# A change to a kernel

A Trainium2 kernel in raw Bass. Each change is traced through the code before it is run; then its result is given, and at the end why.

## The inputs

From the reference program:

~~~python
kernel_name = 'mk_xattn_ffn_d1_seqx_r8_6a6c9f'
~~~

The reference program's inputs, by name, type and shape:

~~~text
x: float32 [16, 256, 128]
ctx_1024: float32 [16, 1601, 128]
mask_BxS2_ik0: int32 [16, 1601]
L0_xattn_Wq: float32 [128, 128]
L0_xattn_bq: float32 [128]
L0_xattn_Wk: float32 [128, 128]
L0_xattn_bk: float32 [128]
L0_xattn_Wv: float32 [128, 128]
L0_xattn_bv: float32 [128]
L0_ffn_norm_scale: float32 [128]
L0_ffn_w_router: float32 [8, 128]
L0_ffn_w_up: float32 [8, 512, 128]
L0_ffn_w_down: float32 [8, 128, 256]
~~~

## The kernel

This version passes the check below. Parts that the changes do not touch are left out, as marked.

~~~python
from contextlib import ExitStack
import concourse.bass as bass
from concourse import mybir
F32 = mybir.dt.float32
F32R = mybir.dt.float32r
I32 = mybir.dt.int32
U32 = mybir.dt.uint32
ALU = mybir.AluOpType
ACT = mybir.ActivationFunctionType
AX = mybir.AxisListType
P = 128
LN_EPS = 1e-5
# ... lines 13 to 16 left out
BANK = 512
def wait(eng, sem, value):
    if not isinstance(value, int) or value > 0:
        eng.wait_ge(sem, value)
def xattn_moe(nc, x, ctx_rows, ctx_cols, mask, wq_t, wk_t, wv, bq, bk, bv, norm_scale, w_router_t,
              w_up_t, w_down_t, out):
    B, SQ, D = x.shape
    SK = ctx_rows.shape[1]
    E, _, H2 = w_up_t.shape
    H = H2 // 2
    QT = SQ // P
    UNITS = B * QT
    SCORE_CHUNKS = 4
    CW = -(-SK // SCORE_CHUNKS)
    CW += CW % 2
    SKE = SCORE_CHUNKS * CW
    TOK = B * SQ
    KT = -(-SK // P)
    TAIL = SK - (KT - 1) * P
    GROUPS = -(-KT // 4)
# ... lines 37 to 39 left out
    PAIRS = B // 2
    RING = 4
    TOP_K = 2
    FIRST_UNITS = UNITS * 3 // 4
# ... lines 44 to 50 left out
    W = D + 2
    KEPT = 8
# ... lines 53 to 67 left out
    x_tiles = x.rearrange("b (p t) d -> b p t d", t=QT)
# ... lines 69 to 74 left out
    with st:
# ... lines 76 to 85 left out
        wv_sb = sb("wv_sb", [P, D])
# ... lines 87 to 96 left out
        ident = sb("ident", [P, P])
# ... lines 98 to 101 left out
        x_in = sb("x_in", [P, 2, QT, D])
# ... lines 103 to 119 left out
        probs_t = attention[:, SKE + 2 * SK:SKE + 2 * SK + KT * P]
# ... lines 121 to 127 left out
        o_t = sb("o_t", [P, 2, P])
# ... lines 129 to 131 left out
        ve2 = sb("ve2", [P, 2])
# ... lines 133 to 139 left out
        xnt = sb("xnt", [P, 2, P])
# ... lines 141 to 143 left out
        sdiff = sb("sdiff", [P, 1])
        e2 = sb("e2", [P, 2, 1])
# ... lines 146 to 149 left out
        kept = sb("kept", [P, KEPT, TOP_K, W])
# ... lines 151 to 155 left out
        before = sb("before", [P, P])
# ... lines 157 to 188 left out
        ps = st.enter_context(nc.psum_tensor("ps", [P, 8, BANK], F32))
        ps_scores = ps[:, 0:SCORE_CHUNKS, 0:CW]
        ps_turn = ps[:, 4:6, :]
        ps_o = ps[:, 6, :]
        ps_misc = ps[:, 7, :]
        RANK = 384
# ... lines 195 to 201 left out
        s_x = [sem(f"x_loaded{j}") for j in range(2)]
# ... lines 203 to 205 left out
        s_ctxt_low = sem("ctxt_low")
# ... lines 207 to 217 left out
        s_xb = sem("x_plus_bv_ready")
# ... lines 219 to 225 left out
        s_scores = sem("scores_ready")
        s_turned = sem("probs_turned")
        s_pv = sem("pv_done")
        s_attn = sem("attn_ready")
# ... lines 230 to 232 left out
        s_rt = sem("rt_ready")
        s_logits = sem("logits_ready")
# ... lines 235 to 240 left out
        s_pt_act = sem("probs_t_by_act")
        s_ot = sem("o_t_ready")
        s_xtc = sem("xt_copied")
        s_wqkc = sem("query_key_product_copied")
        s_rtc = sem("rt_copied")
        s_e2 = sem("e2_ready")
# ... lines 247 to 253 left out
        s_max = sem("max_done")
# ... lines 255 to 257 left out
        s_gtc = sem("gt_split")
# ... lines 259 to 263 left out
        s_st1 = sem("ln1_stats")
        s_mv1 = sem("ln1_moments")
        s_ve1 = sem("ln1_var_eps")
        s_rs1 = sem("ln1_rstd")
        s_xn1 = sem("xn1_ready")
        s_st2 = sem("ln2_stats")
        s_mv2 = sem("ln2_moments")
        s_ve2 = sem("ln2_var_eps")
        s_rs2 = sem("ln2_rstd")
        s_coef = sem("ln2_coefficients_ready")
        s_mm = sem("minus_mean_ready")
        s_xn2 = sem("xn2_ready")
        s_lg = sem("logits_read")
        s_top = sem("top_ready")
        s_sd = sem("sdiff_ready")
# ... lines 279 to 281 left out
        s_gates = sem("gates_ready")
# ... lines 283 to 288 left out
        s_spot = sem("spots_marked")
# ... lines 290 to 294 left out
        def is_unit(u):
            return not isinstance(u, int) or 0 <= u < UNITS
        def is_block(m):
            return not isinstance(m, int) or 0 <= m < NB
        def run(eng, slot, before_steps, step):
            for u in range(UNITS - 1):
                slot(u // 4, u % 4)
            before_steps()
            for m in range(NB + 3):
                step(m)
                if m in LATE_SLOTS:
                    u = UNITS - 1 + LATE_SLOTS.index(m)
                    slot(u // 4, u % 4)
        def sent(eng, m):
            if m >= 0:
# ... lines 310 to 326 stand in the diff
                sp.dma_start(ctx_sb[0:TAIL, j, KT - 1], ctx_rows[b][(KT - 1) * P:SK]).then_inc(s_ctx[j], 16)
            def load_expert(e):
                wait(sp, s_wup_low, e)
                sp.dma_start(wup_in[:].unsqueeze(1), w_up_t[bass.ds(e, 1)].rearrange("e d h -> d e h")).then_inc(s_wup, 16)
                sp.dma_start(wdn_sb[:, bass.ds(e, 1)],
                             w_down_t[bass.ds(e, 1)].rearrange("e (c p) d -> p e c d", p=P)).then_inc(s_wdn, 16)
# ... lines 333 to 338 stand in the diff
                sp.dma_start(dst, src).then_inc(s_consts, 16)
            load(0, 1)
            load_expert(0)
            for b in range(2, B):
# ... lines 343 to 356 left out
            def scattered(units):
                for r in range(KEPT):
                    sp.wait_ge(s_scat[r], 16 * TOP_K * len(range(r, units, KEPT)))
# ... lines 360 to 373 left out
            def load_parts(u, n):
# ... lines 375 to 378 left out
                if u == 0:
                    sp.wait_ge(s_exp, UNITS)
                    sp.wait_ge(s_pv, UNITS)
# ... lines 382 to 389 left out
            for m in range(NB):
# ... lines 391 to 394 left out
                if 0 <= n < FIRST_UNITS // CH:
# ... lines 396 to 398 left out
            for u in range(FIRST_UNITS, UNITS, CH):
                load_parts(u, CH)
            for n in range(STORED_EARLY, UNITS // CH):
                store(n)
            sp.wait_ge(s_stored, 16 * UNITS // CH)
        N_CONSTS = 4 * 16
        @block.gpsimd
        def _(pool):
            def make_xb(i, j):
                b = 2 * i + j
                pool.wait_ge(s_x[j], 16 * (i + 1))
                wait(pool, s_base, QT * (b - 1))
                wait(pool, s_xn2, QT * (b - 1))
                for t in range(QT):
                    last = pool.tensor_tensor(x1[:, 2 * j + t], x_in[:, j, t], bv_rows[:], ALU.add)
                last.then_inc(s_xb, 1)
            def rstd_of_x(i, j):
# ... lines 416 to 430 stand in the diff
                    pool.wait_ge(s_ve2, u)
                    wait(pool, s_xn2, u - 2)
                    wait(pool, s_base, u - 2)
                    pool.tensor_tensor(rstd2[:, j], ve2[:], minus_half[:], ALU.pow).then_inc(s_rs2, 1)
                    pool.wait_ge(s_rs2, u)
# ... lines 436 to 438 left out
            def count_batch(b):
# ... lines 440 to 448 left out
            def name_results(b):
                r = 2 * b % KEPT
                pool.wait_ge(s_xn2, 2 * b + 2)
                pool.iota(kept[:, r:r + 2, :, D].bitcast(I32), pattern=[[TOP_K, 2], [1, TOP_K]], base=2 * b * TOP_K,
                          channel_multiplier=TOP_K * UNITS).then_inc(s_ids, 1)
            def scatter(n):
                u, c = n // TOP_K, n % TOP_K
                b = u // 2
                if n % (2 * TOP_K) == 0:
                    pool.wait_ge(s_place, b + 1)
                    pool.wait_ge(s_ids, b + 1)
                    pool.wait_ge(s_gates, u + 2)
                pool.indirect_dma_start(rows_in, bass.IndirectOffsetOnAxis(ap=place[:, c, u:u + 1], axis=0),
                                        kept[:, u % KEPT, c], None).then_inc(s_scat[u % KEPT], 16)
# ... lines 463 to 465 left out
            pool.memset(ident[:], 0.0).then_inc(s_pool, 1)
# ... lines 467 to 483 left out
            pool.iota(limit_i[:], pattern=[[REGION, E], [P, UNITS]], base=0, channel_multiplier=0).then_inc(s_tables, 1)
# ... lines 485 to 491 left out
            pool.iota(filler[:, :, D].bitcast(I32), pattern=[[P, FILLS]], base=TOP_K * TOK,
# ... lines 493 to 500 left out
            pool.tensor_copy(regions[:], regions_i[:]).then_inc(s_tables, 1)
            pool.wait_ge(s_tables, 14)
            pool.tensor_copy(before_r[:], before[:]).then_inc(s_tables, 1)
# ... lines 504 to 521 stand in the diff
                                        blk_y[:, m % YR], None).then_inc(s_sent[m % XR], 16)
            for u in range(UNITS - 1):
                slot(u)
            for u, m in enumerate(LATE_SLOTS):
                if m < 3:
                    slot(UNITS - 1 + u)
            for m in range(NB):
# ... lines 529 to 537 stand in the diff
                send_result(m)
        @block.scalar
        def _(act):
            act.wait_ge(s_pool, 3)
            act.activation(warm[:], minus_half[:, 0:1], ACT.Exp)
# ... lines 543 to 545 left out
            def prep_xt(i, j):
                b = 2 * i + j
                act.wait_ge(s_xt, b + 1)
                wait(act, s_gt, b)
                act.activation(xt_sb[:], ps_misc[:, 0:SQ], ACT.Copy).then_inc(s_xtc, 1)
            def norm_unit(u):
                act.wait_ge(s_coef, u + 1)
                if u >= KEPT:
                    act.wait_ge(s_scat[u % KEPT], 16 * TOP_K * (u // KEPT))
                act.activation(kept[:, u % KEPT, :, 0:D], x1[:, u % RING:u % RING + 1].broadcast_to([P, TOP_K, D]),
                               ACT.Identity, bias=shift2[:, u % 2, 1:2], scale=rstd2[:, u % 2, 1:2]).then_inc(s_xn2, 1)
            def add_skip(u):
                act.activation(base_all[:, u], x1[:, u % RING], ACT.Identity, bias=shift2[:, u % 2, 0:1],
                               scale=scale2[:, u % 2]).then_inc(s_base, 1)
            def exp_unit(i, k):
                u = 4 * i + k
                act.wait_ge(s_ebias, u + 1)
                wait(act, s_turned, GROUPS * (u - 1))
# ... lines 564 to 602 stand in the diff
                wait(act, s_scores, QT * (b - 1))
                act.activation(ctxt_high[:, j, 0:SK], ctxt_in[:], ACT.Copy).then_inc(s_ctxt_high, 1)
            def split_up_weights(e):
                act.wait_ge(s_wup, 16 * (e + 1))
                if e == 0:
                    act.wait_ge(s_consts, N_CONSTS)
                act.activation(wup_high[:, bass.ds(e, 1)], wup_in[:].unsqueeze(1), ACT.Copy,
                               scale=norm_col[:]).then_inc(s_wup_high, 1)
            prep_xt(0, 0)
            split_ctxt(0, 0)
            exp_unit(0, 0)
            split_ctxt(0, 1)
            def block_xt(m):
                act.wait_ge(s_bxt, m + 1)
                wait(act, s_up, m - 1)
                act.activation(xt_high[:, m % 2], ps[:, 0, 0:P], ACT.Copy).then_inc(s_xt_high, 1)
            def step(m):
# ... lines 620 to 625 left out
                if is_block(m - 2):
                    act.wait_ge(s_ht, m - 1)
                    wait(act, s_down, m - 3)
                    act.activation(hid_t[:, m % 2], ps[:, 4 + m % 2, 0:HC * P], ACT.Copy).then_inc(s_htc, 1)
# ... lines 630 to 637 left out
        def _(dve):
            def take_waits(n):
                dve.memset(spare[:, n:n + 1], 0.0)
            def ln1_stats(i, j):
                dve.wait_ge(s_x[j], 16 * (i + 1))
                for t in range(QT):
                    last = dve.bn_stats(st1[:, t], x_in[:, j, t])
                last.then_inc(s_st1, 1)
            def ln1_moments(i, j):
                dve.wait_ge(s_st1, 2 * i + j + 1)
                take_waits(0)
                for t in range(QT):
                    last = dve.bn_aggr(mv1[:, t], st1[:, t])
                last.then_inc(s_mv1, 1)
            def ln1_var(i, j):
                dve.wait_ge(s_mv1, 2 * i + j + 1)
                dve.tensor_scalar(ve1[:], mv1[:, :, 1], LN_EPS, None, ALU.add).then_inc(s_ve1, 1)
            def ln1_norm(i, j):
                b = 2 * i + j
                dve.wait_ge(s_rs1, b + 1)
                wait(dve, s_xt, b - 1)
                for t in range(QT):
# ... lines 660 to 670 stand in the diff
            def query_bias(i, j):
                b = 2 * i + j
                dve.wait_ge(s_xn1, b + 1)
                wait(dve, s_ebias, QT * (b - 1))
                take_waits(5)
                for t in range(QT):
                    last = dve.tensor_tensor_reduce(out=xn1_wqbk[:, t], in0=xn1[:, j, t], in1=wqbk_rows[:], scale=1.0, scalar=0.0,
                                                    op0=ALU.mult, op1=ALU.add, accum_out=qbk[:, j, t:t + 1])
                last.then_inc(s_qbk, 1)
            def maximum(i, k):
                u = 4 * i + k
                j = k // 2
                dve.wait_ge(s_scores, u + 1)
# ... lines 684 to 686 left out
                dve.tensor_tensor_reduce(out=scores.rearrange("p (c w) -> p c w", c=SCORE_CHUNKS), in0=ps_scores,
                                         in1=mbias[:, j].rearrange("p (c w) -> p c w", c=SCORE_CHUNKS), scale=1.0,
                                         scalar=LOWEST, op0=ALU.add, op1=ALU.max,
                                         accum_out=smax[:, k:k + 1]).then_inc(s_max, 1)
            def bias_sum(i, k):
                u = 4 * i + k
                j = k // 2
                dve.wait_ge(s_max, u + 1)
                dve.wait_ge(s_qbk, 2 * i + j + 1)
                dve.tensor_scalar(smax2[:, k:k + 1], smax[:, k:k + 1], qbk[:, j, k % 2:k % 2 + 1], -SCALE, ALU.add,
                                  ALU.mult).then_inc(s_max2, 1)
            def bias(i, k):
                u = 4 * i + k
                dve.wait_ge(s_max2, u + 1)
                dve.scalar_tensor_tensor(ebias[:, k:k + 1], qbk[:, k // 2, k % 2:k % 2 + 1], SCALE, smax2[:, k:k + 1],
                                         ALU.mult, ALU.add).then_inc(s_ebias, 1)
            def post_sum(i, kk):
                u = 4 * i + kk
                r = kk % RING
                dve.wait_ge(s_exp, u + 1)
                dve.reciprocal(rsum[:, r:r + 1], esum[:, r:r + 1]).then_inc(s_rsum, 1)
            def post(i, kk):
                u = 4 * i + kk
                r = kk % RING
                dve.wait_ge(s_rsum, u + 1)
                dve.wait_ge(s_attn, u + 1)
                dve.wait_ge(s_xb, (2 * i + kk // 2 + 1))
                dve.scalar_tensor_tensor(x1[:, r], ps_o[:, 0:D], rsum[:, r:r + 1], x1[:, r], ALU.mult,
                                         ALU.add).then_inc(s_x1, 1)
            def ln2_stats(i, kk):
                u = 4 * i + kk
                dve.wait_ge(s_x1, u + 1)
                dve.bn_stats(st2[:], x1[:, kk % RING]).then_inc(s_st2, 1)
            def ln2_moments(i, kk):
                dve.wait_ge(s_st2, 4 * i + kk + 1)
                wait(dve, s_mm, 4 * i + kk)
                take_waits(2)
                dve.bn_aggr(mv2[:], st2[:]).then_inc(s_mv2, 1)
            def ln2_var(i, kk):
                u = 4 * i + kk
                dve.wait_ge(s_mv2, u + 1)
                if u == 0:
                    dve.wait_ge(s_moment_consts, 4)
                dve.scalar_tensor_tensor(ve2[:], ve_mul[:], mv2[:, 1:2], ve_add[:], ALU.mult, ALU.add).then_inc(s_ve2, 1)
                wait(dve, s_coef, u)
                dve.tensor_scalar(minus_mean[:], mv2[:, 0:1], -1.0, None, ALU.mult).then_inc(s_mm, 1)
            def best(i, kk):
                dve.wait_ge(s_logits, 4 * i + kk + 1)
                take_waits(3)
                dve.max(top[:], ps_misc[:, 0:E]).then_inc(s_top, 1)
            def best_index(i, kk):
                dve.wait_ge(s_top, 4 * i + kk + 1)
                take_waits(4)
                dve.max_index(top_i[:], top[:], ps_misc[:, 0:E]).then_inc(s_lg, 1)
            def best_difference(i, kk):
                wait(dve, s_e2, 4 * i + kk)
                dve.tensor_tensor(sdiff[:], top[:, 1:2], top[:, 0:1], ALU.subtract).then_inc(s_sd, 1)
            def best_number(i, kk):
                dve.wait_ge(s_lg, 4 * i + kk + 1)
                dve.tensor_copy(top_f[:, kk % 2], top_i[:, 0:2]).then_inc(s_topf, 1)
            def unit_gates(i, kk):
                return kept[:, (4 * i + kk) % KEPT, :, D + 1]
            def gates_sum(i, kk):
                dve.wait_ge(s_e2, 4 * i + kk + 1)
                dve.tensor_scalar(den[:], e2[:, kk % 2], 1.0, None, ALU.add).then_inc(s_den, 1)
            def gates_hot(i, kk):
                u = 4 * i + kk
                dve.wait_ge(s_topf, u + 1)
                dve.tensor_tensor(hot[:, :, u], iota_f[:].unsqueeze(1).broadcast_to([P, TOP_K, E]),
                                  top_f[:, kk % 2].unsqueeze(2).broadcast_to([P, TOP_K, E]), ALU.is_equal).then_inc(s_hot, 1)
            def gates_first(i, kk):
                dve.wait_ge(s_den, 4 * i + kk + 1)
                dve.wait_ge(s_xn2, 4 * i + kk + 1)
                dve.reciprocal(unit_gates(i, kk)[:, 0:1], den[:]).then_inc(s_w1, 1)
            def gates_second(i, kk):
                dve.wait_ge(s_w1, 4 * i + kk + 1)
                w = unit_gates(i, kk)
                dve.tensor_tensor(w[:, 1:2], w[:, 0:1], e2[:, kk % 2], ALU.mult).then_inc(s_gates, 1)
            def split_ctxt(i, j):
                b = 2 * i + j
                dve.wait_ge(s_ctxt_high, b + 1)
                wait(dve, s_scores, QT * (b - 1))
                dve.tensor_tensor(ctxt_low[:, j, 0:SK], ctxt_in[:], ctxt_high[:, j, 0:SK].bitcast(F32),
                                  ALU.subtract).then_inc(s_ctxt_low, 1)
            def split_up_weights(e):
                dve.wait_ge(s_wup_high, e + 1)
                dve.scalar_tensor_tensor(wup_low[:, bass.ds(e, 1)], wup_in[:].unsqueeze(1), norm_col[:],
                                         wup_high[:, bass.ds(e, 1)].bitcast(F32), ALU.mult, ALU.subtract).then_inc(s_wup_low, 1)
            def last_probs_t(i, k):
                u = 4 * i + k
                dve.wait_ge(s_turned, GROUPS * (u + 1))
# ... lines 778 to 853 stand in the diff
            def ln1(i, j):
                ln1_stats(i, j)
                ln1_moments(i, j)
                ln1_var(i, j)
                ln1_norm(i, j)
            dve.wait_ge(s_wqk, 1)
            dve.tensor_copy(wqk_sb[:], ps_misc[:, 0:D])
            dve.tensor_copy(wqbk_rows[:], ps_misc[:, D:2 * D + 1])
# ... lines 862 to 868 stand in the diff
            maximum(0, 0)
            bias_sum(0, 0)
            bias(0, 0)
            ln1(0, 1)
# ... lines 873 to 879 left out
            def find_places(b):
                us = slice(2 * b, 2 * b + 2)
                dve.wait_ge(s_rank, b + 1)
                if 2 * b + 2 in (FIRST_UNITS, UNITS):
                    g = 0 if 2 * b + 2 == FIRST_UNITS else 1
                    then(dve.tensor_copy(ends_f[:, g], ps_misc[:, RANK + 2 * E:RANK + 3 * E]))
                spots = ps_misc[:, RANK:RANK + 2 * E].rearrange("p (u e) -> p u e", u=2)
                dve.tensor_tensor(spot_k[:], hot[:, :, us], spots.unsqueeze(1).broadcast_to([P, TOP_K, 2, E]),
                                  ALU.mult).then_inc(s_spot, 1)
                dve.wait_ge(s_spot, b + 1)
# ... lines 890 to 903 left out
            def table_full():
                dve.wait_ge(s_tables, 15)
                then(reach(0, ends_f[:, 0], FIRST_UNITS, 1, ALU.is_ge))
                then(reach(1, ends_f[:, 0], FIRST_UNITS, 0, ALU.is_gt))
                dve.tensor_copy(starts[:, E:SEGMENTS].rearrange("p (a e) -> p a e", e=E), reached[:, 0:2])
                dve.tensor_tensor(segments[:, E:2 * E], reached[:, 1], reached[:, 0], ALU.subtract)
                then(dve.tensor_copy(segments[:, 0:E], reached[:, 0]))
                order_segments(E)
# ... lines 912 to 942 left out
            def sum_choices(n):
                if n == 0:
                    dve.wait_ge(s_base, UNITS)
# ... lines 946 to 953 left out
            def step(m):
# ... lines 955 to 964 left out
                if m == LAST_RANK + 1:
                    find_places(B - 1)
# ... lines 967 to 975 left out
            run(dve, slot, lambda: split_block(0), step)
            for n in range(SUMMED_EARLY, 2 * (UNITS // CH)):
                (sum_choices, add_base)[n % 2](n // 2)
        @block.tensor
        def _(pe):
# ... lines 981 to 990 stand in the diff
                last.then_inc(s_xt, 1)
            def prep_gt(i, j):
# ... lines 993 to 1010 stand in the diff
                    pe.wait_ge(s_exp, u + 1)
                if g < 2:
                    wait(pe, *((s_pt_act, 3 * u) if g == 0 else (s_pt_dve, u)))
                else:
                    pe.wait_ge(s_pt_act, 3 * u + g - 1)
                for t in range(4 * g, min(4 * g + 4, KT)):
                    n = batch_part(t)
                    last = pe.transpose(ps_turn[0:n, g % 2, (t - 4 * g) * P:(t - 4 * g + 1) * P],
                                        probs[:, k % 2, t * P:t * P + n], ident[:])
                last.then_inc(s_turned, 1)
            def times_ctx(i, k, g):
# ... lines 1022 to 1026 left out
                if g < GROUPS - 1:
                    pe.wait_ge(s_pt_act, 3 * u + g + 1)
                else:
                    pe.wait_ge(s_pt_dve, u + 1)
                for t in range(4 * g, min(4 * g + 4, KT)):
                    n = batch_part(t)
                    last = pe.matmul(ps_o[:, 0:P], ctx_sb[0:n, j, t], probs_t[0:n, t * P:(t + 1) * P],
                                     start=t == 0, stop=t == KT - 1)
                if g == GROUPS - 1:
                    last.then_inc(s_pv, 1)
# ... lines 1037 to 1087 stand in the diff
                at = 2 * b
                if b == 0:
                    pe.wait_ge(s_tables, 15)
                pe.wait_ge(s_seen, 2 * b + 2)
                pe.wait_ge(s_lg, min(2 * b + 4, UNITS))
                spots = ps_misc[:, RANK:RANK + 2 * E]
                pe.matmul(spots, before_r[:], both[:, 2 * b:2 * b + 2].rearrange("p u e -> p (u e)"), start=True, stop=False)
                last = pe.matmul(spots, ones_r[:], seen[:, at:at + 2].rearrange("p u e -> p (u e)"), start=False, stop=True)
                if 2 * b + 2 in (FIRST_UNITS, UNITS):
                    last = pe.matmul(ps_misc[:, RANK + 2 * E:RANK + 3 * E], ones_r[:], seen[:, at + 2], start=True, stop=True)
                last.then_inc(s_rank, 1)
            def turn_block(m):
                pe.wait_ge(s_blk[m % XR], 16 * (m // XR + 1))
                wait(pe, s_xt_low, m)
                pe.transpose(ps[:, 0, 0:P], blk_x[:, m % XR, 0:D], ident[:]).then_inc(s_bxt, 1)
# ... lines 1103 to 1109 left out
            def step(m):
# ... lines 1111 to 1114 left out
                if is_block(m):
# ... lines 1116 to 1119 left out
                    for n, (rows, weights) in enumerate(products):
                        last = pe.matmul(ps[:, 2 + m % 2], rows[:, m % 2],
                                         weights[:, bass.ds(e, 1)].rearrange("p a h -> p (a h)"), start=n == 0,
                                         stop=n == len(products) - 1)
                    last.then_inc(s_up, 1)
                    if m % CH == CH - 1 and is_block(m + 1):
                        load_owners(m + 1)
                if is_block(m - 2):
# ... lines 1128 to 1132 left out
                    for c in range(HC):
                        last = pe.transpose(ps[:, 4 + m % 2, c * P:(c + 1) * P], hid[:, m % 2, c * P:(c + 1) * P], ident[:])
                    last.then_inc(s_ht, 1)
                if is_block(m - 3):
# ... lines 1137 to 1141 left out
                    for c in range(HC):
                        last = pe.matmul(ps[:, (1, 6)[m % 2], 0:D], hid_t[:, (m - 3) % 2, c * P:(c + 1) * P],
# ... lines 1144 to 1185 left out
~~~

## The check

Each version is built for the chip and then run in the instruction-level simulator with its race detector on. The run must end, and the outputs must be finite and agree with the reference within bounds. A version can fail by a data race, a semaphore race, a deadlock, NaN or inf, wrong values, a read of memory that it has not written, or a refusal by the build. The simulator fills memory that was never written with NaN and refuses most reads of bytes that still belong to an earlier tile.

## Change 1, to the kernel above

~~~diff
--- before.py
+++ after.py
@@ -310,17 +310,20 @@
                 eng.wait_ge(s_sent[m % XR], 16 * (m // XR + 1))
         @block.sync
         def _(sp):
+            def load_x(b):
+                wait(sp, s_xn1, b - 1)
+                wait(sp, s_xb, b - 1)
+                sp.dma_start(x_in[:, b % 2], x_tiles[b]).then_inc(s_x[b % 2], 16)
             def load(i, j):
                 b = 2 * i + j
-                wait(sp, s_xn1, b - 1)
-                wait(sp, s_xb, b - 1)
-                sp.dma_start(x_in[:, j], x_tiles[b]).then_inc(s_x[j], 16)
                 wait(sp, s_ctxt_low, b)
                 sp.dma_start(ctxt_in[:], ctx_cols[b]).then_inc(s_ctxt, 16)
                 if isinstance(i, int) and b == 0:
                     sp.wait_ge(s_mstore, 16)
                 wait(sp, s_max, QT * (b - 1))
                 sp.dma_start(mbias[:, j, 0:SK], mbias_dram[b].partition_broadcast(P)).then_inc(s_mbias[j], 16)
+                if b + 1 < B:
+                    load_x(b + 1)
                 wait(sp, s_pv, QT * (b - 1))
                 sp.dma_start(ctx_sb[:, j, 0:KT - 1],
                              ctx_rows[b][0:(KT - 1) * P].rearrange("(t p) d -> p t d", p=P)).then_inc(s_ctx[j], 16)
@@ -333,6 +336,7 @@
             sp.dma_start(mask_i, mask).then_inc(s_mask, 16)
             for dst, src in ((wqt_sb[:], wq_t), (wkt_sb[:], wk_t), (bq_col[:], bq), (bk_col[:], bk)):
                 sp.dma_start(dst, src).then_inc(s_consts_qk, 16)
+            load_x(0)
             load(0, 0)
             for dst, src in ((wv_sb[:], wv), (wr_in[:], w_router_t), (bv_rows[:], bv.partition_broadcast(P)),
                              (norm_col[:], norm_scale)):
@@ -416,15 +420,7 @@
                 pool.wait_ge(s_ve1, 2 * i + j + 1)
                 wait(pool, s_xn1, 2 * i + j)
                 pool.tensor_tensor(rstd1[:], ve1[:], minus_half[:], ALU.pow).then_inc(s_rs1, 1)
-            def slot_first(i, k):
-                u = 4 * i + k
-                if k % 2 == 1 and is_unit(u + 3):
-                    rstd_of_x(i + 1, k // 2)
-                if k == 3 and is_unit(u + 1):
-                    make_xb(i + 1, 0)
-                if k == 1 and is_unit(u):
-                    make_xb(i, 1)
-            def slot_second(i, k):
+            def coefficients(i, k):
                 u = 4 * i + k
                 if is_unit(u - 1):
                     j = (k - 1) % 2
@@ -504,18 +500,24 @@
             pool.wait_ge(s_consts, N_CONSTS)
             make_xb(0, 0)
             def slot(u):
-                slot_first(u // 4, u % 4)
-                b = (u - 6) // 2
-                turn = range(4 * b + 2 * (u % 2), 4 * b + 2 * (u % 2) + 2) if u >= 6 else ()
-                if turn:
-                    scatter(turn[0])
-                slot_second(u // 4, u % 4)
-                if turn:
-                    scatter(turn[1])
-                if u % 2 == 0 and 4 <= u:
-                    count_batch((u - 4) // 2)
-                if u % 2 == 1 and 5 <= u:
-                    name_results((u - 5) // 2)
+                b = u // 2
+                coefficients(u // 4, u % 4)
+                if u % 2 == 0:
+                    if b >= 3:
+                        scatter(4 * (b - 3))
+                    if b >= 2:
+                        count_batch(b - 2)
+                        name_results(b - 2)
+                    if b >= 3 and u != 2 * B + 2:
+                        scatter(4 * (b - 3) + 1)
+                else:
+                    if b + 2 < B:
+                        rstd_of_x((b + 2) // 2, b % 2)
+                    if b + 1 < B:
+                        make_xb((b + 1) // 2, (b + 1) % 2)
+                    if b >= 3:
+                        scatter(4 * (b - 3) + 2)
+                        scatter(4 * (b - 3) + 3)
             def send_result(m):
                 pool.wait_ge(s_y2, m + 1)
                 pool.indirect_dma_start(parts, bass.IndirectOffsetOnAxis(ap=blk_x[:, m % XR, D:D + 1].bitcast(I32), axis=0),
@@ -529,9 +531,8 @@
                 if m + 3 in LATE_SLOTS:
                     slot(UNITS - 1 + LATE_SLOTS.index(m + 3))
                 if m + 2 == LATE_SLOTS[3]:
-                    name_results(B - 1)
-                    for n in range(2):
-                        scatter(TOP_K * (UNITS - 3) + n)
+                    for n in range(TOP_K + 1):
+                        scatter(TOP_K * (UNITS - 4) + 1 + n)
                 if m == LAST_RANK:
                     for n in range(2 * TOP_K):
                         scatter(TOP_K * (UNITS - 2) + n)
@@ -564,39 +565,67 @@
                 wait(act, s_rsum, u - 3)
                 act.activation(probs[:, k % 2], scores[:, 0:SK], ACT.Exp, bias=ebias[:, k:k + 1], scale=SCALE,
                                accum_out=esum[:, k:k + 1]).then_inc(s_exp, 1)
-            def slot(i, k):
-                u = 4 * i + k
-                nxt = (i, k // 2 + 1) if k < 2 else (i + 1, 0)
-                prep = k % 2 == 0 and is_unit(u + 2)
+            def copy_turned_row(u):
+                act.wait_ge(s_rt, u + 1)
+                wait(act, s_logits, u - 1)
+                act.activation(xnt[:, u % 2], ps_misc[:, 0:P], ACT.Copy).then_inc(s_rtc, 1)
+            def copy_probs_t(u, g):
+                act.wait_ge(s_turned, GROUPS * u + g + 1)
+                if g == 0:
+                    wait(act, s_pv, u)
+                act.activation(probs_t[:, g * BANK:(g + 1) * BANK], ps_turn[:, g % 2], ACT.Copy).then_inc(s_pt_act, 1)
+            def copy_o(u):
+                act.wait_ge(s_pv, u + 1)
+                wait(act, s_attn, u - 1)
+                act.activation(o_t[:, u % 2], ps_o[:, 0:P], ACT.Copy).then_inc(s_ot, 1)
+            def second_gate(u):
+                act.wait_ge(s_sd, u + 1)
+                wait(act, s_gates, u - 1)
+                act.activation(e2[:, u % 2], sdiff[:], ACT.Exp).then_inc(s_e2, 1)
+            def even_slot(i, k):
+                u = 4 * i + k
+                if is_unit(u + 2):
+                    prep_xt(*((i, 1) if k == 0 else (i + 1, 0)))
+                if is_unit(u):
+                    copy_probs_t(u, 0)
+                    copy_probs_t(u, 1)
                 if is_unit(u - 2):
                     norm_unit(u - 2)
-                if k % 2 == 1 and is_unit(u + 3):
+                    copy_turned_row(u - 2)
+                if is_unit(u):
+                    copy_probs_t(u, 2)
+                if is_unit(u - 2):
+                    add_skip(u - 2)
+                if k == 2 and is_unit(u):
+                    split_up_weights(i)
+                if is_unit(u + 1):
+                    exp_unit(i, k + 1)
+                if is_unit(u):
+                    copy_o(u)
+                if is_unit(u - 2):
+                    second_gate(u - 2)
+            def odd_slot(i, k):
+                u = 4 * i + k
+                if is_unit(u - 2):
+                    norm_unit(u - 2)
+                    copy_turned_row(u - 2)
+                if is_unit(u):
+                    copy_probs_t(u, 0)
+                if is_unit(u - 2):
+                    add_skip(u - 2)
+                if is_unit(u):
+                    copy_probs_t(u, 1)
+                    copy_probs_t(u, 2)
+                if is_unit(u + 3):
                     split_ctxt(i + 1, k // 2)
-                if is_unit(u - 2):
-                    act.wait_ge(s_rt, u - 1)
-                    wait(act, s_logits, u - 3)
-                    act.activation(xnt[:, k % 2], ps_misc[:, 0:P], ACT.Copy).then_inc(s_rtc, 1)
-                    add_skip(u - 2)
-                wait(act, s_pv, min(u, UNITS) if isinstance(u, int) else u)
-                for g in range(GROUPS - 1):
-                    if is_unit(u):
-                        act.wait_ge(s_turned, GROUPS * u + g + 1)
-                        act.activation(probs_t[:, g * BANK:(g + 1) * BANK], ps_turn[:, g % 2],
-                                       ACT.Copy).then_inc(s_pt_act, 1)
-                    if prep and g == 0:
-                        prep_xt(*nxt)
                 if is_unit(u + 1):
                     exp_unit(*((i, k + 1) if k < 3 else (i + 1, 0)))
                 if is_unit(u):
-                    act.wait_ge(s_pv, u + 1)
-                    wait(act, s_attn, u - 1)
-                    act.activation(o_t[:, k % 2], ps_o[:, 0:P], ACT.Copy).then_inc(s_ot, 1)
-                if is_unit(u - 2):
-                    act.wait_ge(s_sd, u - 1)
-                    wait(act, s_gates, u - 3)
-                    act.activation(e2[:, (k - 2) % 2], sdiff[:], ACT.Exp).then_inc(s_e2, 1)
-                if k == 1 and is_unit(u):
-                    split_up_weights(i)
+                    copy_o(u)
+                if is_unit(u - 2):
+                    second_gate(u - 2)
+            def slot(i, k):
+                (even_slot, odd_slot)[k % 2](i, k)
             def split_ctxt(i, j):
                 b = 2 * i + j
                 act.wait_ge(s_ctxt, 16 * (b + 1))
@@ -660,11 +689,13 @@
                     last = dve.tensor_scalar(xn1[:, j, t, 0:D], x_in[:, j, t], mv1[:, t, 0:1], rstd1[:, t:t + 1],
                                              ALU.subtract, ALU.mult)
                 last.then_inc(s_xn1, 1)
-            def prep_gt(i, j):
+            def gt_first(i, j):
                 b = 2 * i + j
                 dve.wait_ge(s_gt, b + 1)
                 wait(dve, s_scores, QT * (b - 1))
                 dve.tensor_scalar(gt_high[:, j], ps_misc[:, 0:SQ], side_sb[:, 0:1], None, ALU.add).then_inc(s_gth, 1)
+            def gt_second(i, j):
+                b = 2 * i + j
                 dve.wait_ge(s_gth, b + 1)
                 dve.scalar_tensor_tensor(gt_low[:, j], ps_misc[:, 0:SQ], side_sb[:, 0:1], gt_high[:, j].bitcast(F32),
                                          ALU.add, ALU.subtract).then_inc(s_gtc, 1)
@@ -778,76 +809,102 @@
                 wait(dve, s_pv, u)
                 dve.tensor_copy(probs_t[0:TAIL, (KT - 1) * P:KT * P],
                                 ps_turn[0:TAIL, (GROUPS - 1) % 2, 0:P]).then_inc(s_pt_dve, 1)
-            def slot(i, k):
-                u = 4 * i + k
-                nxt = (i, k // 2 + 1) if k < 2 else (i + 1, 0)
-                following = (i, k + 1) if k < 3 else (i + 1, 0)
-                prep = k % 2 == 0 and is_unit(u + 2)
-                ln1 = k % 2 == 1 and is_unit(u + 3)
-                ahead = (i + 1, k // 2)
+            def even_slot(i, k):
+                u = 4 * i + k
+                prep = is_unit(u + 2)
+                nxt = (i, 1) if k == 0 else (i + 1, 0)
                 if prep:
                     split_ctxt(*nxt)
-                if k == (3 if i < PAIRS - 1 else 2) and is_unit(u):
-                    split_up_weights(i)
-                if not prep and is_unit(u - 3):
+                if is_unit(u - 1):
+                    post_sum(i, k - 1)
+                    post(i, k - 1)
+                    ln2_stats(i, k - 1)
+                if prep:
+                    gt_first(*nxt)
+                if is_unit(u - 1):
+                    ln2_moments(i, k - 1)
+                if prep:
+                    gt_second(*nxt)
+                if is_unit(u - 1):
+                    ln2_var(i, k - 1)
+                if is_unit(u + 1):
+                    maximum(i, k + 1)
+                    bias_sum(i, k + 1)
+                if is_unit(u - 3):
                     gates_sum(i, k - 3)
-                if ln1:
-                    ln1_stats(*ahead)
-                if not prep and is_unit(u - 3):
+                if is_unit(u + 1):
+                    bias(i, k + 1)
+                if is_unit(u):
+                    last_probs_t(i, k)
+                if is_unit(u - 2):
+                    best(i, k - 2)
+                if is_unit(u - 3):
                     gates_hot(i, k - 3)
                     gates_first(i, k - 3)
+                if is_unit(u - 2):
+                    best_index(i, k - 2)
+                if is_unit(u + 4):
+                    ln1_stats(i + 1, k // 2)
+                if is_unit(u - 3):
                     gates_second(i, k - 3)
-                if ln1:
-                    ln1_moments(*ahead)
+                if is_unit(u - 2):
+                    best_difference(i, k - 2)
+                    best_number(i, k - 2)
+                if is_unit(u + 4):
+                    ln1_moments(i + 1, k // 2)
+                if u == UNITS - 2:
+                    split_up_weights(i)
+                if u == FIRST_UNITS + 4:
+                    table_full()
+            def odd_slot(i, k):
+                u = 4 * i + k
+                following = (i, k + 1) if k < 3 else (i + 1, 0)
                 if is_unit(u - 1):
                     post_sum(i, k - 1)
-                if ln1:
-                    ln1_var(*ahead)
+                if is_unit(u + 1):
+                    query_bias(*((i, 1) if k == 1 else (i + 1, 0)))
                 if is_unit(u - 1):
                     post(i, k - 1)
-                if is_unit(u - 2):
-                    best(i, k - 2)
-                    best_index(i, k - 2)
+                if is_unit(u - 3):
+                    gates_sum(i, k - 3)
+                if is_unit(u - 1):
+                    ln2_stats(i, k - 1)
+                if is_unit(u - 3):
+                    gates_hot(i, k - 3)
+                if is_unit(u - 1):
+                    ln2_moments(i, k - 1)
+                if is_unit(u - 3):
+                    gates_first(i, k - 3)
+                if is_unit(u - 1):
+                    ln2_var(i, k - 1)
                 if is_unit(u + 1):
                     maximum(*following)
-                if is_unit(u + 1):
                     bias_sum(*following)
+                if is_unit(u - 3):
+                    gates_second(i, k - 3)
                 if is_unit(u + 1):
                     bias(*following)
                 if is_unit(u - 2):
+                    best(i, k - 2)
+                if is_unit(u + 3):
+                    ln1_var(i + 1, k // 2)
+                if is_unit(u - 2):
+                    best_index(i, k - 2)
+                if is_unit(u):
+                    last_probs_t(i, k)
+                if is_unit(u - 2):
                     best_difference(i, k - 2)
-                if is_unit(u - 1):
-                    ln2_stats(i, k - 1)
-                if prep and is_unit(u - 3):
-                    gates_sum(i, k - 3)
-                if is_unit(u - 1):
-                    ln2_moments(i, k - 1)
-                if prep and is_unit(u - 3):
-                    gates_hot(i, k - 3)
-                if is_unit(u) and not prep:
-                    last_probs_t(i, k)
-                if is_unit(u - 1):
-                    ln2_var(i, k - 1)
-                if prep and is_unit(u - 3):
-                    gates_first(i, k - 3)
-                if prep and is_unit(u - 3):
-                    gates_second(i, k - 3)
-                if is_unit(u - 2):
                     best_number(i, k - 2)
-                if ln1:
-                    ln1_norm(*ahead)
-                if prep:
-                    prep_gt(*nxt)
-                if is_unit(u) and prep:
-                    last_probs_t(i, k)
-                if prep:
-                    query_bias(*nxt)
-                if u % 2 == 1 and u >= 5:
+                if k == 3 and is_unit(u + 1):
+                    split_up_weights(i)
+                if is_unit(u + 3):
+                    ln1_norm(i + 1, k // 2)
+                if u >= 5:
                     find_places((u - 5) // 2)
-                if u == FIRST_UNITS + 4:
-                    table_full()
                 if u == FIRST_UNITS + 5:
                     table_rows(0, FULL, E)
+            def slot(i, k):
+                (even_slot, odd_slot)[k % 2](i, k)
             dve.wait_ge(s_mask, 16)
             dve.tensor_scalar(mbias_rows, mask_i, 0, MASKED, ALU.is_equal, ALU.mult).then_inc(s_mrows, 1)
             dve.wait_ge(s_iota, 1)
@@ -862,7 +919,8 @@
             dve.tensor_copy(side_sb[:], ps_misc[:, 2 * D + 1:2 * D + 2]).then_inc(s_wqkc, 1)
             ln1(0, 0)
             dve.wait_ge(s_pad, 3)
-            prep_gt(0, 0)
+            gt_first(0, 0)
+            gt_second(0, 0)
             dve.wait_ge(s_ones1, 1)
             query_bias(0, 0)
             split_ctxt(0, 0)
@@ -981,10 +1039,11 @@
             pe.wait_ge(s_consts_qk, N_CONSTS)
             pe.wait_ge(s_pad, 3)
             pe.wait_ge(s_ident, 1)
-            def prep_xt(i, j, routed):
+            def prep_xt(i, j):
                 b = 2 * i + j
                 pe.wait_ge(s_xn1, b + 1)
-                wait(pe, s_lg, routed)
+                wait(pe, s_lg, 2 * b - 4)
+                wait(pe, s_spot, b - 3)
                 wait(pe, s_gtc, b)
                 for t in range(QT):
                     last = pe.transpose(ps_misc[:, t * P:(t + 1) * P], xn1[:, j, t, 0:D], ident[:])
@@ -993,18 +1052,20 @@
                 b = 2 * i + j
                 pe.wait_ge(s_xtc, b + 1)
                 pe.matmul(ps_misc[:, 0:SQ], wqk_sb[:], xt_sb[:], start=True, stop=True).then_inc(s_gt, 1)
-            def score(i, k):
+            def score(i, k, chunks):
                 u = 4 * i + k
                 j = k // 2
-                pe.wait_ge(s_gtc, 2 * i + j + 1)
-                pe.wait_ge(s_ctxt_low, 2 * i + j + 1)
-                wait(pe, s_max, u)
-                for c in range(SCORE_CHUNKS):
+                if 0 in chunks:
+                    pe.wait_ge(s_gtc, 2 * i + j + 1)
+                    pe.wait_ge(s_ctxt_low, 2 * i + j + 1)
+                    wait(pe, s_max, u)
+                for c in chunks:
                     products = ((gt_high, ctxt_high), (gt_high, ctxt_low), (gt_low, ctxt_high))
                     for m, (queries, keys) in enumerate(products):
                         last = pe.matmul(ps_scores[:, c], queries[:, j, (k % 2) * P:(k % 2 + 1) * P],
                                          keys[:, j, c * CW:(c + 1) * CW], start=m == 0, stop=m == len(products) - 1)
-                last.then_inc(s_scores, 1)
+                if SCORE_CHUNKS - 1 in chunks:
+                    last.then_inc(s_scores, 1)
             def turn(i, k, g):
                 u = 4 * i + k
                 if g == 0:
@@ -1037,51 +1098,86 @@
             def route(i, kk):
                 pe.wait_ge(s_rtc, 4 * i + kk + 1)
                 pe.matmul(ps_misc[:, 0:E], xnt[:, kk % 2], wr_sb[:], start=True, stop=True).then_inc(s_logits, 1)
-            def slot(i, k):
-                u = 4 * i + k
-                nxt = (i, k // 2 + 1) if k < 2 else (i + 1, 0)
-                prep = k % 2 == 0 and is_unit(u + 2)
+            def turn_row(u):
+                pe.wait_ge(s_xn2, u + 1)
+                wait(pe, s_lg, u)
+                if u % 2 == 0:
+                    if is_unit(u + 4):
+                        pe.wait_ge(s_gtc, u // 2 + 3)
+                    wait(pe, s_spot, u // 2 - 1)
+                pe.transpose(ps_misc[:, 0:P], kept[:, u % KEPT, 0, 0:D], ident[:]).then_inc(s_rt, 1)
+            def attend(u):
+                pe.wait_ge(s_ot, u + 1)
+                pe.matmul(ps_o[:, 0:D], o_t[:, u % 2], wv_sb[:], start=True, stop=True).then_inc(s_attn, 1)
+            def even_slot(i, k):
+                u = 4 * i + k
+                nxt = (i, 1) if k == 0 else (i + 1, 0)
+                first, second = range(SCORE_CHUNKS // 2), range(SCORE_CHUNKS // 2, SCORE_CHUNKS)
                 if is_unit(u + 1):
-                    score(*((i, k + 1) if k < 3 else (i + 1, 0)))
+                    score(i, k + 1, first)
+                if is_unit(u + 2):
+                    prep_xt(*nxt)
+                if is_unit(u - 1):
+                    attend(u - 1)
                 if is_unit(u):
                     turn(i, k, 0)
-                if is_unit(u - 2):
-                    pe.wait_ge(s_xn2, u - 1)
-                    wait(pe, s_lg, u - 2)
-                    if k % 2 == 0:
-                        wait(pe, s_spot, (u - 4) // 2)
-                    if k % 2 == 1 and is_unit(u + 1):
-                        pe.wait_ge(s_gtc, (2 * i + k // 2 + 2))
-                    pe.transpose(ps_misc[:, 0:P], kept[:, (u - 2) % KEPT, 0, 0:D], ident[:]).then_inc(s_rt, 1)
+                if is_unit(u + 2):
+                    prep_gt(*nxt)
+                if is_unit(u):
+                    turn(i, k, 1)
+                if is_unit(u + 1):
+                    score(i, k + 1, second)
+                if is_unit(u):
+                    turn(i, k, 2)
+                if is_unit(u - 2):
+                    turn_row(u - 2)
+                if is_unit(u):
+                    turn(i, k, 3)
+                    times_ctx(i, k, 0)
+                    times_ctx(i, k, 1)
+                if is_unit(u - 2):
+                    route(i, k - 2)
+                if is_unit(u):
+                    times_ctx(i, k, 2)
+                    times_ctx(i, k, 3)
+            def odd_slot(i, k):
+                u = 4 * i + k
+                following = (i, k + 1) if k < 3 else (i + 1, 0)
+                first, second = range(SCORE_CHUNKS // 2), range(SCORE_CHUNKS // 2, SCORE_CHUNKS)
+                if is_unit(u + 1):
+                    score(*following, first)
                 if is_unit(u - 1):
-                    pe.wait_ge(s_ot, u)
-                    pe.matmul(ps_o[:, 0:D], o_t[:, (k - 1) % 2], wv_sb[:], start=True, stop=True).then_inc(s_attn, 1)
+                    attend(u - 1)
+                if is_unit(u):
+                    turn(i, k, 0)
+                if is_unit(u - 2):
+                    turn_row(u - 2)
+                if is_unit(u + 1):
+                    score(*following, second)
                 if is_unit(u):
                     turn(i, k, 1)
+                    turn(i, k, 2)
                 if is_unit(u - 2):
                     route(i, k - 2)
-                if prep:
-                    prep_xt(*nxt, u - 1)
                 if is_unit(u):
                     times_ctx(i, k, 0)
-                    turn(i, k, 2)
                     turn(i, k, 3)
                     times_ctx(i, k, 1)
-                if u % 2 == 1 and u >= 5:
+                    times_ctx(i, k, 2)
+                if u >= 5:
                     rank_batch((u - 5) // 2)
-                if prep:
-                    prep_gt(*nxt)
-                if is_unit(u):
-                    times_ctx(i, k, 2)
+                if is_unit(u):
                     times_ctx(i, k, 3)
+            def slot(i, k):
+                (even_slot, odd_slot)[k % 2](i, k)
             pe.matmul(ps_misc[:, 0:D], wqt_sb[:], wkt_sb[:], start=True, stop=True)
             pe.matmul(ps_misc[:, D:2 * D], bk_col[:].broadcast_to([P, P]), wqt_sb[:], start=True, stop=True)
             pe.matmul(ps_misc[:, 2 * D:2 * D + 1], bq_col[:].broadcast_to([P, P]), bk_col[:], start=True, stop=True)
             pe.matmul(ps_misc[:, 2 * D + 1:2 * D + 2], wkt_sb[:], bq_col[:], start=True, stop=True).then_inc(s_wqk, 1)
             pe.wait_ge(s_wqkc, 1)
-            prep_xt(0, 0, 0)
+            prep_xt(0, 0)
             prep_gt(0, 0)
-            score(0, 0)
+            score(0, 0, range(SCORE_CHUNKS))
             pe.wait_ge(s_consts, N_CONSTS)
             pe.wait_ge(s_wr, 1)
             def rank_batch(b):
~~~

### Trace

1. The hunks in order.
 - SP: `load_x(b)` is split out of `load` (x_in, s_x, waits s_xn1 and s_xb). `load(b)` now issues `load_x(b + 1)` after mbias, and `load_x(0)` comes first.
 - Pool: `slot_first` is gone and `slot_second` is renamed `coefficients`. `slot` reorders coefficients, scatter, count_batch, name_results, rstd_of_x and make_xb. The tail scatters change too.
 - ACT: helpers are added, with even and odd slots. probs_t, xnt, o_t, e2 and the up-weight split move.
 - DVE: `prep_gt` is split in two. The even and odd slots have a new order over ps_misc, ve2, mv2, top, sdiff and gates.
 - PE: `prep_xt` gets fixed waits, `score` is split by chunks, `turn_row` and `attend` are added, with new slots over banks 0-7.

2. x_in. `load_x(b)` waits for s_xn1 and s_xb >= b-1, so batch b-2 in the same half has been consumed. Can it hang? load(1) issues load_x(2), needing s_xb >= 1: make_xb(0,0) needs the constants, which are queued before load(0,1). load(2) issues load_x(3), needing s_xb >= 2 from Pool slot 1, which needs only DVE slot 1. DVE first wants batch 3 in slot 2. In general load_x(b+1) needs Pool slot 2b-3 and is wanted in DVE slot 2b-2. The printed lines show no cycle. The lines that place load_expert are left out.

3. Pool tail, with UNITS = 2B. Slot 2B scatters 4(B-3) and 4(B-3)+1, and slot 2B+1 scatters +2 and +3. Slot 2B+2 scatters 4(B-2) and names batch B-1. The late block issues TOP_K*(UNITS-4)+1, +2 and +3, which are 4(B-2)+1..+3. LAST_RANK issues the last four. Every n occurs once, in order. name_results in slot u waits for s_xn2 >= u-2, met by ACT slot u-1.

4. PE against bank 7, even slot u with b = u/2+1. `wait(pe, s_lg, 2 * b - 4)` is u-2, so the logits of unit u-3, routed in slot u-1, have been read. `s_spot >= b-3` covers rank batch b-4, issued in slot u-1. `turn_row(u-2)` waits for s_gtc >= (u-2)/2+3 = u/2+2, exactly this batch's second read. rank_batch in odd u waits for s_lg >= 2b+4 = u-1, which is unit u-2. The bank 7 accesses traced here are ordered.

5. ps_turn and ACT. PE even order is turn 0, turn 1, score second half, turn 2 (s_pt_act >= 3u+1), turn_row, turn 3 (3u+2). ACT copies group 0, group 1, norm, row, group 2. Turn 1 waits for s_pt_dve >= u, given by last_probs_t(u-1) in DVE slot u-1. Turn_row needs coefficient unit u-2, the first thing in Pool slot u-1. No cycle. For odd u, ACT does norm and the row before group 0; PE does turn 0 and turn_row before turn 1. This agrees.

6. score halves. The first half waits for s_max >= u+1 when scoring unit u+1, so DVE has finished reading banks 0-3. s_scores rises only after chunk 3. It closes.

7. Single buffers on DVE: what the new order takes away. ve2 is one `[P, 2]` tensor. DVE writes it in ln2_var: `dve.scalar_tensor_tensor(ve2[:], ...)`, then `wait(dve, s_coef, u)`, then minus_mean. Pool reads it in coefficients: `pool.tensor_tensor(rstd2[:, j], ve2[:], minus_half[:], ALU.pow)`. The s_coef wait stands after the ve2 write, so it does not protect ve2. What orders DVE's write for unit v after Pool's read for unit v-1?

8. Old order, slot u (v = u-1): `best(i, k - 2)` ran before ln2_var(k-1). It waits for s_logits >= u-1, hence the route of unit u-2, its s_rtc and s_xn2, and so `act.wait_ge(s_coef, u - 1)` and Pool's rs2 of unit u-2. That was the protection. In both new slots, ln2_var(u-1) precedes best(u-2).

9. Other protection, even u: ln1_norm in DVE slot u-1 waits for s_rs1, raised by rstd_of_x in Pool slot u-1 after coefficients(u-1), which itself waited for s_rs2. That covers even u while ln1 work remains.

10. Odd u, tried with u = 3 (ve2 of unit 2 against Pool slot 2 reading unit 1). Waits on DVE before that write:
 - Slot 2: post(1) needs s_xb >= 1. ln2_moments(1) waits for s_mm >= 1. ln2_var(1) waits for s_coef >= 1, which is unit 0 only. best(0) waits for s_logits >= 1, unit 0 again. ln1_stats(1,0+1) waits for x of batch 3, whose load needs s_xb >= 2 from Pool slot 1, before Pool slot 2.
 - Slot 3: post_sum(2) waits for s_exp >= 3, issued at the end of ACT slot 1. query_bias has s_xn1 and s_ebias, raised by DVE itself. post(2) waits for s_attn >= 3 (o_t of unit 2, ACT slot 2, whose norm_unit(0) waited for s_coef >= 1) and s_xb >= 2 (Pool slot 1). ln2_moments(2) waits for s_mm >= 2, which is DVE's own.
 None reaches s_rs2 >= 2 or s_coef >= 2.

11. Could PE carry it indirectly? attend(2) follows PE slot 2, whose turn_row(0) needs s_xn2 >= 1, and score(4) first half, which needs DVE slot 2 results and split_ctxt of batch 2 (ACT slot 1, SP load(2)). ACT slot 2 ends with copy_o(2), having met only unit 0's coefficients. norm_unit(1) is ACT slot 3, and nothing before the write waits for it. Lines 684-686 of maximum are left out; the maximum in slot 3 comes after the write, and the one in slot 2 can concern only inputs earlier than Pool slot 2 on the printed evidence.

12. A middle trip, u = 9: DVE writes ve2 of unit 8. Waits before it reach units up to 6 through gates_sum, gates_first and best, while Pool slot 8 reads unit 7. Same gap. At the tail (u = UNITS-2, even) rstd_of_x has ended, so step 9's cover disappears too.

13. sdiff and e2: best_difference waits for s_e2 up to the previous unit, and second_gate waits for s_gates. gates_second(u-3) precedes best_difference(u-2) on DVE. These close.

14. The Trainium skill says engines run in parallel and meet only through semaphores, so Pool's read and DVE's next write of ve2 are unordered on every odd slot from 3 on. No build fault and no cycle was found. The forecast is a data race on ve2, reported before any wrong value matters.

Verdict before the run: it fails with a data race (chance of passing: 12 in 100).

### Result

The version failed with a data race.

~~~text
RaceCondition: Single-core race (core 0)
WRITE(ve2) without proper synchronization with prior op READ(ve2) which is Pool instruction #46, but this WRITE is only synchronized with Pool instructions through #45.
Prior Instruction I-1002 :  PL TensorTensor wait:S[ln2_var_eps]>=2 out=[dt.float32@rstd2_set+2:[[4, 128], [1, 2]]] in=[dt.float32@ve2_set:[[2, 128], [1, 2]], dt.float32@minus_half_set:[[2, 128], [1, 2]]] op=AluOpType.pow  update:S[ln2_rstd]++1
Current Instruction I-3924 : DVE TensorScalarPtr wait:S[ln2_moments]>=3 out=[dt.float32@ve2_set:[[2, 128], [1, 2]]] in=[dt.float32@ve_mul_set:[[2, 128], [1, 2]], dt.float32@mv2_set+1:[[2, 128], [1, 1]], dt.float32@ve_add_set:[[2, 128], [1, 2]]] op0=AluOpType.mult reverse0=False op1=AluOpType.add reverse1=False apply_transpose=False is_tensor_scalar_addr=False is_scalar_tensor_tensor=True is_tensor_tensor_scan=False negate_second_output=False  update:S[ln2_var_eps]++1
~~~

## Trying a fix

Steps 7 to 10 found it: I-1002, waiting for ln2_var_eps >= 2, reads ve2 for unit 1; I-3924, waiting for ln2_moments >= 3, writes unit 2. DVE must first see s_rs2 >= 2, which that read raises. One wait in ln2_var serves every slot.

~~~diff
--- before.py
+++ after.py
@@ -756,4 +756,5 @@
             def ln2_var(i, kk):
                 u = 4 * i + kk
+                wait(dve, s_rs2, u)
                 dve.wait_ge(s_mv2, u + 1)
                 if u == 0:
~~~

Before writing ve2 for unit u, DVE now waits for the completion of Pool's read for unit u-1. Pool raises that count from the earlier ve2 write, and DVE already waits for s_coef >= u just afterwards, so no new cycle is expected. The next s_rs2 increment follows the new write, so the wait is exact. The remaining risk is another lost ordering that this race hid, perhaps in left-out lines or the tail. Chance of passing: 84 in 100.

The patched version passed the check.

The pass confirms that `wait(dve, s_rs2, u)` orders the pair and brings no deadlock in the simulator; the patched version was not run on a chip. The patch cures the fault. It gives up only DVE's freedom to write `ve2` while Pool still works on the unit before, and it keeps the change's slot order. Every `ln2_var` passes through this line, so no second `ve2` write needs mending.

## Why change 1 failed

The rule that decides the case is that a single buffer may be rewritten only after a wait that covers its last read on another engine. It comes from the code and the run; the Trainium skill's architecture page adds that engines run in parallel and synchronize only through semaphores. Before the change, `best(i, k - 2)` stood ahead of `ln2_var(i, k - 1)` and carried that wait indirectly. A chip is exposed too: an early DVE write could give one unit the variance of the next. The run reported the race and no wrong value.

The trace in hindsight. The forecast before the change's run was right. Steps 8 and 10 decided it, and both conclusions hold. One detail is false: step 11 says that ACT slot 2 ends with `copy_o(2)`, but `even_slot` still runs `second_gate(u - 2)`, here unit 0, after it. That adds nothing about unit 1, so the conclusion stands. Step 10's list is also incomplete: in slot 3 it leaves out `gates_sum`, `gates_hot` and `gates_first` for unit 0. Their waits on another engine, `s_e2 >= 1` and `s_xn2 >= 1`, add nothing about unit 1. In slot 2 it leaves out, among others, `s_gt >= 3` of `gt_first`, `s_scores >= 4` of `maximum` and `s_turned` of `last_probs_t`; PE raises these in its slot 2, where the only row turned is unit 0's. It also places the exp of unit 2 at the end of ACT slot 1, but `copy_o` of unit 1 still follows it there; this changes nothing either. Step 11 rested partly on lines left out of `maximum`; the message settles that they do not order this pair. Step 12's further places, unit 8 and the tail slot `UNITS - 2`, were not reported separately for the failing version. The repair's wait stands in every `ln2_var`, so the patched version covers them too. The no-cycle findings of steps 2 and 5 fit the passing run.

To carry over. When a change reorders steps on one engine, list for each buffer that is written again, single or one slot of a ring, the wait that covered its next write, including one carried indirectly by a neighbouring step such as `best`, and recheck it at the new position for both slot parities.
